# A change to a kernel

A Trainium2 kernel in raw Bass. Each change is traced through the code before it is run; then its result is given, and at the end why.

## The inputs

From the reference program:

~~~python
kernel_name = 'mk_gnn_resnorm_d1_gnn_r8_773186'
_drawn_inputs = setup_inputs
def setup_inputs(seed: int=0):
    np.random.seed(seed)
    _w = jnp.asarray
    def _rec_inputs():
        import jax
        import jax.numpy as jnp
        _gk = jax.random.key(seed)
        x = -0.000202 + 1 * jax.random.normal(jax.random.fold_in(_gk, 1), (6250, 128), jnp.float32)
        _s = jax.random.randint(jax.random.fold_in(_gk, 2), (50000,), 0, 6250, jnp.int32)
        _d = jax.random.randint(jax.random.fold_in(_gk, 3), (50000,), 0, 6250, jnp.int32)
        _loop = jnp.arange(6250, dtype=jnp.int32)
        src = jnp.concatenate([_s, _d, _loop])
        dst = jnp.concatenate([_d, _s, _loop])
        _o = jnp.argsort(dst, stable=True)
        src = src[_o]
        dst = dst[_o]
        edge_type_8 = jax.random.randint(jax.random.fold_in(_gk, 12), (106250,), 0, 8, jnp.int32)
        return (x, src, dst, edge_type_8)
    x, src, dst, edge_type_8 = _rec_inputs()
    def _L0_gnn_setup():
        import jax, jax.numpy as jnp
        import numpy as np
        N = 6250
        E = 200000
        D = 128
        R = 8
        L = 3
        def _rgcn_layer(x, src, dst, edge_type, W, W_root, b):
            n = x.shape[0]
            out = x @ W_root + b
            x_src = x[src]
            for r in range(R):
                mask = (edge_type == r).astype(x.dtype)
                agg = jax.ops.segment_sum(x_src * mask[:, None], dst, num_segments=n)
                cnt = jax.ops.segment_sum(mask, dst, num_segments=n)
                mean = agg / jnp.maximum(cnt, 1.0)[:, None]
                out = out + mean @ W[r]
            return out
        key = jax.random.key(seed)
        ks = jax.random.split(key, 6)
        x = jax.random.normal(ks[0], (N, D), dtype=jnp.float32)
        edge_index = jax.random.randint(ks[1], (2, E), 0, N)
        edge_type = jax.random.randint(ks[2], (E,), 0, R)
        scale = 1.0 / np.sqrt(D)
        Ws = jax.random.normal(ks[3], (L, R, D, D), dtype=jnp.float32) * scale
        W_roots = jax.random.normal(ks[4], (L, D, D), dtype=jnp.float32) * scale
        bs = jnp.zeros((L, D), dtype=jnp.float32)
        return {'x': x, 'edge_index': edge_index, 'edge_type': edge_type, 'Ws': Ws, 'W_roots': W_roots, 'bs': bs}
    _L0_gnn_all = _L0_gnn_setup()
    _L0_gnn_in = {k: v for k, v in _L0_gnn_all.items() if k in ('Ws', 'W_roots', 'bs')}
    del _L0_gnn_all
    return {'x': x, 'src': src, 'dst': dst, 'edge_type_8': edge_type_8, 'L0_gnn_Ws': _L0_gnn_in['Ws'], 'L0_gnn_W_roots': _L0_gnn_in['W_roots'], 'L0_gnn_bs': _L0_gnn_in['bs']}
def setup_inputs(seed=0):
    import zlib
    import numpy as np
    out = dict(_drawn_inputs(seed))
    spreads = {'L0_gnn_bs': (0.0, 0.1)}
    factors = {}
    for name, (base, spread) in spreads.items():
        noise = np.random.default_rng([zlib.crc32(name.encode()), seed]).standard_normal(out[name].shape)
        drawn = base * np.exp(spread * noise) if base else spread * noise
        out[name] = jnp.asarray(drawn.astype(out[name].dtype))
    for name, factor in factors.items():
        out[name] = (out[name] * factor).astype(out[name].dtype)
    return out
~~~

## The kernel

This version passes the check below. Parts that the changes do not touch are left out, as marked.

~~~python
from contextlib import ExitStack
import concourse.bass as bass
from concourse import mybir
F32 = mybir.dt.float32
BF16 = mybir.dt.bfloat16
I32 = mybir.dt.int32
ALU = mybir.AluOpType
ACT = mybir.ActivationFunctionType
AX = mybir.AxisListType
N = 6250
E = 106250
D = 128
R = 8
L = 3
P = 128
EPS = 1e-5
RAW = -(-E // (P * P))
FULL = E // (P * P)
TAIL = (E - FULL * P * P) // P
REST = E - FULL * P * P - TAIL * P
CH = 32
GT = 4
G = CH // GT
PAIR = 2 * GT
NI = -(-E // (P * CH))
assert NI % 2 == 0
NT = NI * CH
WIN = 16
KEYS = R * WIN
BUCKETS = -(-N // WIN)
BWIN = 32
CT = 8
PARTS = 3
NO_TYPE = 2000
BLK = 512
NB = -(-N // BLK)
NS = -(-N // P)
TB = BLK // P
NTAIL = N - (NS - 1) * P
NPAD = N + WIN
BPAD = BUCKETS + BWIN
def rgcn(nc, x, src, dst, typ, Ws, Wr, bs, out, table):
    with ExitStack() as ctx:
        def sb(name, shape, dt):
            return ctx.enter_context(nc.sbuf_tensor(name, shape, dt))
        def sem(name):
            return ctx.enter_context(nc.semaphore(name))
        def pair(name):
            return [sem(f"{name}{i}") for i in range(2)]
        ident = sb("ident", [P, P], F32)
        ident_bf = sb("ident_bf", [P, P], BF16)
        zeros = sb("zeros", [P, P], BF16)
        iota_1 = sb("iota_1", [P, P], F32)
        iota_bf = sb("iota_bf", [P, P, CT], BF16)
# ... lines 55 to 58 left out
        low_bkt = sb("low_bkt", [P, RAW], F32)
        src_t = sb("src_t", [P, RAW * P], I32)
        rel_t = sb("rel_t", [P, RAW * P], F32)
        typ_t = sb("typ_t", [P, RAW * P], F32)
        cell_t = sb("cell_t", [P, RAW * P], BF16)
        brel_t = sb("brel_t", [P, RAW * P], F32)
        rel_k = sb("rel_k", [P, NT], F32)
        brel_k = sb("brel_k", [P, NT + CH], F32)
        crel_k = rel_k
        crel_bf = sb("crel_bf", [P, NT], BF16)
        key = sb("key", [P, NT], F32)
        weight = sb("weight", [P, NT + CH], F32)
        base_f = sb("base_f", [1, RAW * P], F32)
        span_f = sb("span_f", [1, RAW * P], F32)
        bucket_f = brel_k[0:1, 0:NT]
        over_f = key[0:1, :]
        reach_f = weight[0:1, 0:NT]
        first_f = sb("first_f", [1, NI], F32)
        count_k = sb("count_k", [1, NI + 1], I32)
        base_0 = sb("base_0", [1, NT + CH], I32)
        base_k = sb("base_k", [1, NT + CH], I32)
        bucket_0 = sb("bucket_0", [1, NT + CH], I32)
        bucket_k = sb("bucket_k", [1, NT + CH], I32)
        span_i = sb("span_i", [1, 5], I32)
        passes = sb("passes", [1, 2], I32)
        idx = sb("idx", [P, 2, G, GT], I32)
        ring = sb("ring", [P, 2, G, GT, D], F32)
        onehot = sb("onehot", [P, 2, GT, KEYS], F32)
        oh_cell = sb("oh_cell", [P, 2, P, GT], BF16)
        count_cell = sb("count_cell", [P, 2, P, CT], BF16)
        count_bkt = sb("count_bkt", [P, 2, BWIN, CH], BF16)
        oh_cell_t = sb("oh_cell_t", [P, 2, GT * P], BF16)
        oh_bkt = sb("oh_bkt", [P, CH, 2], BF16)
        picked = sb("picked", [P, CH, 2, PARTS], F32)
        sums = sb("sums", [D, 2, R, PAIR, WIN], F32)
        inverse = sb("inverse", [P, BPAD], F32)
        inv_rest = sb("inv_rest", [P, BPAD], F32)
        inv_parts = sb("inv_parts", [P, BPAD, PARTS], BF16)
        with ExitStack() as early:
            def sb_early(name, shape, dt):
                return early.enter_context(nc.sbuf_tensor(name, shape, dt))
# ... lines 100 to 109 left out
        x_rows = out_t[:, :].rearrange("p (t d) -> p t d", d=D)
# ... lines 111 to 119 left out
        ps_a = [ctx.enter_context(nc.psum_tensor(f"ps_a{i}", [P, BLK], F32)) for i in range(2)]
        ps_o = [ctx.enter_context(nc.psum_tensor(f"ps_o{i}", [P, BLK], F32)) for i in range(2)]
        ps_r = [ctx.enter_context(nc.psum_tensor(f"ps_r{i}", [P, BLK], F32)) for i in range(2)]
        ps_c = ps_a
        ps_w = ctx.enter_context(nc.psum_tensor("ps_w", [P, BLK], F32))
        dst_in = sem("dst_in")
        typ_in = sem("typ_in")
        src_in = sem("src_in")
        x_in = sem("x_in")
        w_in = sem("w_in")
        table_in = sem("table_in")
# ... lines 131 to 148 left out
        windows_free = sem("windows_free")
        cell_full = pair("cell_full")
        cell_free = pair("cell_free")
        turned_full = pair("turned_full")
        turned_free = pair("turned_free")
        windows_full = sem("windows_full")
        weights_full = sem("weights_full")
        weights_free = sem("weights_free")
        h_ready = sem("h_ready")
        w_ready = sem("w_ready")
        w_used = sem("w_used")
        root_added = sem("root_added")
        sums_ready = [sem(f"sums_ready_{e}") for e in ("pe", "act")]
        rows_full = pair("rows_full")
        table_ready = sem("table_ready")
        idx_full = [[sem(f"idx_full{h}_{q}") for q in range(G)] for h in range(2)]
        gathered = [[sem(f"gathered{h}_{q}") for q in range(G)] for h in range(2)]
# ... lines 166 to 185 left out
        def take(eng, credit):
            eng.wait_ge(credit, 1)
            eng.sem_inc(credit, -1)
        def load_value(eng, ap, lo, hi, why):
            _, v = nc.values_load_multi_w_load_instructions(
                ap, engines=[eng.engine], min_val=lo, max_val=hi, skip_runtime_bounds_check_because=why)
            return v
        def load_passes(eng):
            return load_value(eng, passes[0:1, 0:1], 1, BUCKETS + 1, "a span of nodes over the window")[0]
        def load_bases(eng, start, n):
            return load_value(eng, base_k[0:1, bass.ds(start, n)], 0, N, "the chip clamps them to N")
        def load_buckets(eng, start, n):
            return load_value(eng, bucket_k[0:1, bass.ds(start, n)], 0, BUCKETS,
                              "the chip clamps them to the number of buckets")
        def block_cols(n):
            return min(BLK, N - n * BLK)
        def tile_rows(n):
            return min(P, N - n * P)
        def blocks_of(n):
            return range(n * TB, min((n + 1) * TB, NS))
        block = ctx.enter_context(nc.Block())
        @block.sync
        def _(sp):
            cut = FULL * P * P
            sp.wait_ge(raw_cleared, 3)
            for raw, flat, landed in ((raw_dst, dst, dst_in), (raw_typ, typ, typ_in), (raw_src, src, src_in)):
                sp.dma_start(raw[:, 0:FULL, :], flat[0:cut].rearrange("(b p e) -> p b e", p=P, e=P))\
# ... lines 213 to 218 left out
                if raw is raw_dst:
                    sp.dma_start(raw[TAIL:TAIL + 1, FULL, REST:P],
                                 flat[E - (P - REST):E].rearrange("(p e) -> p e", p=1)).then_inc(landed, 16)
                    for tile in range(TAIL + 1, NT - FULL * P):
                        sp.dma_start(raw[tile:tile + 1, FULL, :],
                                     flat[E - P:E].rearrange("(p e) -> p e", p=1)).then_inc(landed, 16)
            def load_weights(layer, landed):
                sp.dma_start(w_rel[:, :, :], Ws[bass.ds(layer, 1), :, :, :].rearrange("l r k d -> k (l r) d"))\
                  .then_inc(w_in, 16)
                sp.dma_start(w_root[:, :], Wr[bass.ds(layer, 1), :, :].rearrange("l k d -> (l k) d"))\
                  .then_inc(w_in, 16)
                sp.dma_start(bias[:, :], bs[bass.ds(layer, 1), :].rearrange("l d -> d l"))\
                  .then_inc(w_in, 16)
                sp.wait_ge(w_in, landed)
                sp.sem_inc(w_ready, 1)
            load_weights(0, 48)
            with sp.Fori(1, L) as layer:
                take(sp, w_used)
                load_weights(layer, layer * 48 + 48)
                for n in range(NB):
                    take(sp, rows_full[n % 2])
                    lo, cols = n * BLK, block_cols(n)
                    if cols == BLK:
                        sp.dma_start(table[lo:lo + BLK, :].rearrange("(t p) d -> p t d", p=P),
                                     rows[:, n * TB:(n + 1) * TB, :]).then_inc(table_in, 16)
                    else:
                        sp.dma_start(table[lo:N, :], rows[0:cols, n * TB, :]).then_inc(table_in, 16)
                sp.wait_ge(table_in, layer * (16 * NB))
                sp.sem_inc(table_ready, 1)
            take(sp, h_free)
            whole = (NS - 1) * P
            sp.dma_start(x_again[:, 0:NS - 1, :], x[0:whole, :].rearrange("(t p) d -> p t d", p=P))\
              .then_inc(x_in, 16)
            sp.dma_start(x_again[0:NTAIL, NS - 1, :], x[whole:N, :]).then_inc(x_in, 16)
            for n in range(NB):
                take(sp, out_full)
                lo, cols = n * BLK, block_cols(n)
                if cols == BLK:
                    sp.dma_start(out[lo:lo + BLK, :].rearrange("(t p) d -> p t d", p=P),
                                 rows[:, n * TB:(n + 1) * TB, :]).then_inc(out_in, 16)
                else:
                    sp.dma_start(out[lo:N, :], rows[0:cols, n * TB, :]).then_inc(out_in, 16)
            sp.wait_ge(out_in, 16 * NB)
        @block.gpsimd
        def _(pool):
# ... lines 264 to 272 left out
            def gather_pass(source):
                with pool.Fori(0, NI // 2):
                    for h in range(2):
                        for q in range(G):
                            take(pool, idx_full[h][q])
                            for t in range(GT):
                                nc.gpsimd.indirect_dma_start(
                                    out=ring[:, h, q, t, :], out_offset=None, in_=source,
                                    in_offset=bass.IndirectOffsetOnAxis(ap=idx[:, h, q, t:t + 1], axis=0))\
                                  .then_inc(gathered[h][q], 16)
            take(pool, passes_ready[2])
            count_of = load_passes(pool)
# ... lines 285 to 291 left out
        def _(dve):
            def done(ins):
                ins.then_inc(dve_step, 1)
                dve.wait_ge(dve_step, 1)
                dve.sem_inc(dve_step, -1)
            dve.wait_ge(dst_in, 16 * (4 + NT - FULL * P - TAIL - 1))
            nc.vector.tensor_scalar(bkt_i[:, :, :], raw_dst[:, :, :], WIN.bit_length() - 1, None,
                                    ALU.arith_shift_right)
# ... lines 300 to 327 left out
            for row in (base_f, span_f):
                for b in range(2):
                    lo, hi = b * BLK, min((b + 1) * BLK, RAW * P)
                    take(dve, r_full_dve[b])
                    done(nc.vector.tensor_copy(row[0:1, lo:hi], ps_r[b][0:1, 0:hi - lo]))
                    dve.sem_inc(r_free[b], 1)
            done(nc.vector.tensor_copy(base_0[:, :], base_f[:, 0:NT + CH]))
            nc.vector.tensor_scalar(bucket_0[:, :], base_0[:, :], WIN.bit_length() - 1, None,
                                    ALU.arith_shift_right)
            done(nc.vector.tensor_reduce(span_i[0:1, 0:1], span_f[0:1, :], AX.X, ALU.max))
            done(nc.vector.tensor_scalar(span_i[0:1, 1:2], span_i[0:1, 0:1], WIN.bit_length() - 1, None,
                                         ALU.arith_shift_right))
# ... lines 340 to 357 left out
            counts_of = load_value(dve, passes[0:1, 1:2], 1, BUCKETS, "buckets over a window's")[0]
            def cells(start, q):
                b = q % 2
                take(dve, cell_free[b])
                nc.vector.tensor_tensor(
                    oh_cell[:, b, :, :],
                    cell_t[:, bass.ds(start + q * GT, GT)].unsqueeze(1).broadcast_to([P, P, GT]),
                    iota_bf[:, :, 0:GT], ALU.is_equal).then_inc(cell_full[b], 1)
            def count_cells(unit, g):
                take(dve, count_cell_free[g % 2])
                nc.vector.tensor_tensor(
                    count_cell[:, g % 2, :, :],
                    cell_t[:, bass.ds(unit * CH + g * CT, CT)].unsqueeze(1).broadcast_to([P, P, CT]),
                    iota_bf[:, :, :], ALU.is_equal).then_inc(count_cell_full[g % 2], 1)
            def add_counts(entry, h):
                start = load_value(dve, count_k[0:1, bass.ds(entry, 1)], 0, BUCKETS,
                                   "the chip clamps them to the number of buckets")[0]
                here = inverse[:, bass.ds(start, BWIN)]
                done(nc.vector.tensor_tensor(here, here, ps_c[h][:, 0:BWIN], ALU.add))
                dve.sem_inc(count_free[h], 1)
# ... lines 378 to 410 left out
            take(dve, index_ready)
            done(nc.vector.tensor_copy(src_t[:, NT:NT + 2 * CH], src_t[:, 0:2 * CH]))
            def first_windows():
                nc.vector.tensor_copy(base_k[:, :], base_0[:, :])
                nc.vector.tensor_copy(bucket_k[:, :], bucket_0[:, :])
                nc.vector.tensor_copy(brel_k[:, :], brel_t[:, 0:NT + CH])
                done(nc.vector.tensor_copy(rel_k[:, :], rel_t[:, 0:NT]))
            def next_windows():
                nc.vector.tensor_scalar(base_k[:, :], base_k[:, :], float(WIN), float(N), ALU.add, ALU.min)
                nc.vector.tensor_scalar(bucket_k[:, :], bucket_k[:, :], 1.0, float(BUCKETS), ALU.add, ALU.min)
                nc.vector.tensor_scalar(brel_k[:, :], brel_k[:, :], 1.0, None, ALU.subtract)
                done(nc.vector.tensor_scalar(rel_k[:, :], rel_k[:, :], float(WIN), None, ALU.subtract))
            def weights(start):
                take(dve, weights_full)
                dve.sem_inc(turned_free[(G - 1) % 2], 1)
                done(nc.vector.tensor_tensor(
                    oh_bkt[:, :, 0:2], brel_k[:, bass.ds(start, CH)].unsqueeze(2).broadcast_to([P, CH, 2]),
                    iota_bf[:, 0:2, 0].unsqueeze(1).broadcast_to([P, CH, 2]), ALU.is_equal))
                done(nc.vector.tensor_tensor(
                    picked[:, :, :, :], ps_w[:, 0:CH * 2 * PARTS].rearrange("p (c w k) -> p c w k", w=2, k=PARTS),
                    oh_bkt[:, :, 0:2].unsqueeze(3).broadcast_to([P, CH, 2, PARTS]), ALU.mult))
                dve.sem_inc(weights_free, 1)
                done(nc.vector.tensor_reduce(weight[:, bass.ds(start, CH)],
                                             picked[:, :, :, :].rearrange("p c w k -> p c (w k)"), AX.X, ALU.add))
            def keys():
                done(nc.vector.tensor_tensor(key[:, :], typ_t[:, 0:NT], rel_k[:, :], ALU.add))
                done(nc.vector.scalar_tensor_tensor(key[:, :], rel_k[:, :], 0.0, key[:, :], ALU.is_ge, ALU.mult))
                done(nc.vector.scalar_tensor_tensor(key[:, :], rel_k[:, :], float(WIN), key[:, :],
                                                    ALU.is_lt, ALU.mult))
            def weigh(it, q, t):
                b, col = q % 2, it * CH + (q * GT + t)
                ins = nc.vector.tensor_scalar(
                    onehot[:, b, t, :], iota_1[:, :], key[:, bass.ds(col, 1)],
                    weight[:, bass.ds(col, 1)], ALU.is_equal, ALU.mult)
                if t + 1 == GT:
                    ins.then_inc(oh_full[b], 1)
            def refill(it, h, q):
                take(dve, oh_free[q % 2])
                nc.vector.tensor_copy(idx[:, h, q, :], src_t[:, bass.ds((it + 2) * CH + q * GT, GT)])\
                  .then_inc(idx_full[h][q], 1)
            def add_out(start, q, t):
                b, at = q // 2 % 2, (q % 2 * GT + t) * WIN
                here = out_t[:, bass.ds(start[t], WIN)]
                take(dve, added)
                nc.vector.tensor_tensor(here, here, ps_o[b][:, at:at + WIN], ALU.add).then_inc(added, 1)
            def slot(it, h, q):
                if q < G:
                    refill(it, h, q)
                    cells((it + 1) * CH, q)
                if q >= 2:
                    start = load_bases(dve, it * CH + (q - 2) * GT, GT)
                    if q % 2 == 0:
                        take(dve, o_full[(q - 2) // 2 % 2])
                        dve.sem_inc(sums_free[(q - 2) // 2 % 2], 1)
                for t in range(GT):
                    if q + 2 < G:
                        weigh(it, q + 2, t)
                    if q >= 2:
                        add_out(start, q - 2, t)
                if q >= 2 and q % 2 == 1:
                    dve.wait_ge(added, 1)
                    dve.sem_inc(o_free[(q - 2) // 2 % 2], 1)
            def layer_sums():
                first_windows()
                with dve.Fori(0, count_of):
                    dve.sem_inc(windows_full, 1)
                    keys()
                    for q in range(G):
                        cells(0, q)
                    weights(0)
                    take(dve, root_added)
                    with dve.Fori(0, NI // 2) as two:
                        for h in range(2):
                            it = two * 2 + h
                            for q in range(2):
                                for t in range(GT):
                                    weigh(it, q, t)
                            for q in range(G + 2):
                                slot(it, h, q)
                            weights((it + 1) * CH)
                    take(dve, windows_free)
                    next_windows()
                dve.wait_ge(added, 1)
# ... lines 494 to 507 left out
            def add_residual(n):
                b, part, tiles = n % 2, tile_rows(n * TB), len(blocks_of(n))
                take(dve, r_full_dve[b])
                nc.vector.tensor_tensor(
                    rows[0:part, n * TB:n * TB + tiles, :], x_again[0:part, n * TB:n * TB + tiles, :],
                    ps_r[b][0:part, 0:tiles * D].rearrange("p (t d) -> p t d", d=D), ALU.add)\
                    .then_inc(residual_in, 1)
            def take_stats(n):
                dve.wait_ge(residual_in, n + 1)
                dve.sem_inc(r_free[n % 2], 1)
                for s in blocks_of(n):
                    part = tile_rows(s)
                    ins = nc.vector.bn_stats(stats[0:part, s, :], rows[0:part, s, :])
                ins.then_inc(stats_in, 1)
            def take_moments(n):
                dve.wait_ge(stats_in, n + 1)
                for s in blocks_of(n):
                    part = tile_rows(s)
                    ins = nc.vector.bn_aggr(moments[0:part, s, :], stats[0:part, s, :])
                ins.then_inc(var_ready, 1)
            def invert(n):
                dve.wait_ge(std_ready, n + 1)
                part, lo, hi = tile_rows(n * TB), n * TB, n * TB + len(blocks_of(n))
                nc.vector.reciprocal(rstd[0:part, lo:hi], std[0:part, lo:hi]).then_inc(rstd_ready, 1)
                dve.wait_ge(rstd_ready, n + 1)
                nc.vector.scalar_tensor_tensor(shift[0:part, lo:hi], moments[0:part, lo:hi, 0], -1.0,
                                               rstd[0:part, lo:hi], ALU.mult, ALU.mult)\
                    .then_inc(shift_ready, 1)
            dve.wait_ge(x_in, 64)
            for n in range(NB + 3):
                if n < NB:
# ... lines 539 to 546 left out
        def _(act):
            def done(ins):
                ins.then_inc(act_step, 1)
                act.wait_ge(act_step, 1)
                act.sem_inc(act_step, -1)
            whole = (NS - 1) * P
            act.dma_start(x_rows[:, 0:NS - 1, :], x[0:whole, :].rearrange("(t p) d -> p t d", p=P))\
               .then_inc(x_in, 16)
            act.dma_start(x_rows[0:NTAIL, NS - 1, :], x[whole:N, :]).then_inc(x_in, 16)
            for b in range(2):
                act.sem_inc(a_free[b], 1)
            def to_columns(to):
                for b in range(2):
                    lo, hi = b * BLK, min((b + 1) * BLK, RAW * P)
                    take(act, r_full_act[b])
                    done(nc.scalar.copy(to[:, lo:hi], ps_r[b][:, 0:hi - lo]))
                    act.sem_inc(r_free[b], 1)
# ... lines 564 to 567 left out
            for h in range(2):
                for q in range(G):
                    at = h * CH + q * GT
                    nc.scalar.copy(idx[:, h, q, :], src_t[:, at:at + GT]).then_inc(idx_full[h][q], 1)
            to_columns(rel_t)
            to_columns(typ_t)
# ... lines 574 to 582 left out
            done(nc.scalar.activation(out_t[:, N:NPAD], ident[:, 0:WIN], ACT.Copy, scale=0.0))
            def turned(q):
                b = q % 2
                take(act, r_full_act[b])
                act.sem_inc(cell_free[b], 1)
                take(act, turned_free[b])
                done(nc.scalar.copy(oh_cell_t[:, b, :], ps_r[b][:, :]))
                act.sem_inc(r_free[b], 1)
                act.sem_inc(turned_full[b], 1)
            def evacuate(q):
                a, b, at = q % 2, q // 2 % 2, q % 2 * GT
                take(act, a_full[a])
                act.sem_inc(oh_free[a], 1)
                if q % 2 == 0:
                    take(act, sums_free[b])
                done(nc.scalar.copy(sums[:, b, :, at:at + GT, :].rearrange("p r t w -> p t r w"),
                                    ps_a[a][:, :].rearrange("p (t r w) -> p t r w", r=R, t=GT)))
                act.sem_inc(a_free[a], 1)
                if q % 2 == 1:
                    act.sem_inc(sums_full[b], 1)
            def root_and_sums(last=False):
                for n in range(NB):
                    b, cols = n % 2, block_cols(n)
                    take(act, r_full_act[b])
                    done(nc.scalar.activation(out_t[:, n * BLK:n * BLK + cols], ps_r[b][:, 0:cols],
                                              ACT.Identity, bias=bias[:, 0:1]))
                    act.sem_inc(r_free[b], 1)
                if last:
                    act.sem_inc(h_free, 1)
                with act.Fori(0, count_of):
                    act.sem_inc(root_added, 1)
                    for q in range(G):
                        turned(q)
                    with act.Fori(0, NI):
                        evacuate(0)
                        for q in range(G):
                            if q + 1 < G:
                                evacuate(q + 1)
                            if q >= 1:
                                turned(q - 1)
                        turned(G - 1)
            with act.Fori(0, L - 1):
                root_and_sums()
                take(act, sums_ready[1])
# ... lines 627 to 651 left out
        def _(pe):
            for b in range(2):
                pe.sem_inc(r_free[b], 1)
                pe.sem_inc(sums_free[b], 1)
                pe.sem_inc(o_free[b], 1)
                pe.sem_inc(turned_free[b], 1)
                pe.sem_inc(cell_free[b], 1)
                pe.sem_inc(count_free[b], 1)
            pe.sem_inc(count_cell_free[0], 1)
            pe.sem_inc(weights_free, 1)
            pe.wait_ge(const_ready, 3)
            take(pe, low_ready)
            for cols in (low, high):
# ... lines 665 to 670 left out
            def to_columns(raw):
                for b in range(2):
                    take(pe, r_free[b])
                    for n in range(b * TB, min((b + 1) * TB, RAW)):
                        ins = nc.tensor.transpose(ps_r[b][:, (n - b * TB) * P:(n - b * TB + 1) * P],
                                                  raw[:, n, :], ident[:, :])
                    ins.then_inc(r_full_act[b], 1)
# ... lines 678 to 686 left out
            for b in range(2):
                lo, hi = b * BLK, min((b + 1) * BLK, NT)
                take(pe, r_free[b])
                nc.tensor.matmul(ps_r[b][:, 0:hi - lo], ones[:, :], over_f[:, lo:hi], start=True, stop=True)\
                    .then_inc(r_full_dve[b], 1)
            pe.wait_ge(x_in, 32)
            for n in range(NB):
                b = n % 2
# ... lines 695 to 703 left out
            with pe.Fori(0, counts_of):
# ... lines 705 to 707 left out
                with pe.Fori(0, NI // 2):
                    for h in range(2):
                        take(pe, bkt_full[h])
                        take(pe, count_free[h])
                        for g in range(CH // CT):
# ... lines 713 to 718 left out
                            ins.then_inc(count_cell_free[g % 2], 1)
            def turn(q):
                b = q % 2
                take(pe, cell_full[b])
                take(pe, r_free[b])
                for t in range(GT):
                    ins = nc.tensor.matmul(ps_r[b][:, t * P:(t + 1) * P], oh_cell[:, b, :, t], ident_bf[:, :],
                                           start=True, stop=True)
                ins.then_inc(r_full_act[b], 1)
            def look_up(start, q):
                b = q % 2
                bucket = load_buckets(pe, start + q * GT, GT)
                if q == 0:
                    take(pe, weights_free)
                take(pe, turned_full[b])
                for t in range(GT):
                    at = (q * GT + t) * 2 * PARTS
                    ins = nc.tensor.matmul(ps_w[:, at:at + 2 * PARTS], oh_cell_t[:, b, t * P:(t + 1) * P],
                                           inv_parts[:, bass.ds(bucket[t], 2), :].rearrange("p w k -> p (w k)"),
                                           start=True, stop=True)
                ins.then_inc(turned_free[b] if q + 1 < G else weights_full, 1)
            done_of = pe.alloc_register("gathers_done")
            pe.reg_mov(done_of, 0)
            def sum_edges(h, q, target):
                b = q % 2
                take(pe, oh_full[b])
                take(pe, a_free[b])
                pe.wait_ge(gathered[h][q], target)
                for t in range(GT):
                    ins = nc.tensor.matmul(ps_a[b][:, t * KEYS:(t + 1) * KEYS], ring[:, h, q, t, :],
                                           onehot[:, b, t, :], start=True, stop=True)
                ins.then_inc(a_full[b], 1)
            def apply_types(u):
                b = u % 2
                take(pe, sums_full[b])
                take(pe, o_free[b])
                for r in range(R):
                    ins = nc.tensor.matmul(ps_o[b][:, 0:PAIR * WIN], w_rel[:, r, :],
                                           sums[:, b, r, :, :].rearrange("p t w -> p (t w)"),
                                           start=(r == 0), stop=(r == R - 1))
                ins.then_inc(o_full[b], 1)
            def root_and_sums():
                take(pe, w_ready)
                take(pe, h_ready)
                for n in range(NB):
                    b, cols = n % 2, block_cols(n)
                    take(pe, r_free[b])
                    nc.tensor.matmul(ps_r[b][:, 0:cols], w_root[:, :], h_t[:, n * BLK:n * BLK + cols],
                                     start=True, stop=True).then_inc(r_full_act[b], 1)
                with pe.Fori(0, count_of):
                    take(pe, windows_full)
                    for q in range(G):
                        turn(q)
                        if q > 0:
                            look_up(0, q - 1)
                    look_up(0, G - 1)
                    with pe.Fori(0, NI // 2) as two:
                        pe.reg_add(done_of, done_of, GT * 16)
                        target = pe.snap(done_of)
                        for h in range(2):
                            after = (two * 2 + (h + 1)) * CH
                            sum_edges(h, 0, target)
                            for q in range(G):
                                if q + 1 < G:
                                    sum_edges(h, q + 1, target)
                                if q % 2 == 1:
                                    apply_types(q // 2)
                                if q >= 1:
                                    turn(q - 1)
                                if q >= 2:
                                    look_up(after, q - 2)
                            turn(G - 1)
                            look_up(after, G - 2)
                            look_up(after, G - 1)
                    pe.sem_inc(windows_free, 1)
            with pe.Fori(0, L - 1):
                root_and_sums()
                take(pe, sums_ready[0])
# ... lines 797 to 815 left out
_INS = ["x", "src", "dst", "edge_type_8", "L0_gnn_Ws", "L0_gnn_W_roots", "L0_gnn_bs"]
def kernel(**inputs):
# ... lines 818 to 823 left out
    for name in _INS:
        a = _np.ascontiguousarray(inputs[name])
        arrays[f"in_{name}"] = a
        args.append(nc.dram_tensor(f"in_{name}", a.shape, _mybir.dt.from_np(a.dtype), kind="ExternalInput").ap())
    out = nc.dram_tensor("out_rows", (N, D), F32, kind="ExternalOutput").ap()
    table = nc.dram_tensor("node_table", (N, D), F32, kind="Internal").ap()
# ... lines 830 to 833 left out
~~~

## The check

Each version is built for the chip and then run in the instruction-level simulator with its race detector on. The run must end, and the outputs must be finite and agree with the reference within bounds. A version can fail by a data race, a semaphore race, a deadlock, NaN or inf, wrong values, a read of memory that it has not written, or a refusal by the build. The simulator fills memory that was never written with NaN and refuses most reads of bytes that still belong to an earlier tile. The race detector takes semaphore waits and drains, with what follows from them, as order. Queue order serves between TensorE's matmuls and transposes, except in the row-tile case below; on another engine it does not order a compute instruction's write after an earlier compute instruction's read, whatever the distance. It also counts as data races, when nothing orders them, two engines on one PSUM bank and 32-partition quadrant, reads included; two matmuls from different row tiles of one tiling mode into one bank and quadrant; and two Pool instructions in which different Q7 cores both read or both write the same 16 partitions, the cores being counted from each operand's start partition. A wait on an engine's compute instruction covers its earlier compute instructions. Most reads of SBUF or PSUM bytes last written under another tensor's name are refused, padding included.

## Change 1, to the kernel above

~~~diff
--- before.py
+++ after.py
@@ -21,6 +21,8 @@
 CH = 32
 GT = 4
 G = CH // GT
+LOOK = 4
+AHEAD = 3 * LOOK
 PAIR = 2 * GT
 NI = -(-E // (P * CH))
 assert NI % 2 == 0
@@ -63,11 +65,11 @@
         cell_t = sb("cell_t", [P, RAW * P], BF16)
         brel_t = sb("brel_t", [P, RAW * P], F32)
         rel_k = sb("rel_k", [P, NT], F32)
-        brel_k = sb("brel_k", [P, NT + CH], F32)
+        brel_k = sb("brel_k", [P, NT + AHEAD * GT], F32)
         crel_k = rel_k
         crel_bf = sb("crel_bf", [P, NT], BF16)
         key = sb("key", [P, NT], F32)
-        weight = sb("weight", [P, NT + CH], F32)
+        weight = sb("weight", [P, NT + AHEAD * GT], F32)
         base_f = sb("base_f", [1, RAW * P], F32)
         span_f = sb("span_f", [1, RAW * P], F32)
         bucket_f = brel_k[0:1, 0:NT]
@@ -75,10 +77,10 @@
         reach_f = weight[0:1, 0:NT]
         first_f = sb("first_f", [1, NI], F32)
         count_k = sb("count_k", [1, NI + 1], I32)
-        base_0 = sb("base_0", [1, NT + CH], I32)
-        base_k = sb("base_k", [1, NT + CH], I32)
-        bucket_0 = sb("bucket_0", [1, NT + CH], I32)
-        bucket_k = sb("bucket_k", [1, NT + CH], I32)
+        base_0 = sb("base_0", [1, NT + AHEAD * GT], I32)
+        base_k = sb("base_k", [1, NT + AHEAD * GT], I32)
+        bucket_0 = sb("bucket_0", [1, NT + AHEAD * GT], I32)
+        bucket_k = sb("bucket_k", [1, NT + AHEAD * GT], I32)
         span_i = sb("span_i", [1, 5], I32)
         passes = sb("passes", [1, 2], I32)
         idx = sb("idx", [P, 2, G, GT], I32)
@@ -88,8 +90,8 @@
         count_cell = sb("count_cell", [P, 2, P, CT], BF16)
         count_bkt = sb("count_bkt", [P, 2, BWIN, CH], BF16)
         oh_cell_t = sb("oh_cell_t", [P, 2, GT * P], BF16)
-        oh_bkt = sb("oh_bkt", [P, CH, 2], BF16)
-        picked = sb("picked", [P, CH, 2, PARTS], F32)
+        oh_bkt = sb("oh_bkt", [P, LOOK * GT, 2], BF16)
+        picked = sb("picked", [P, LOOK * GT, 2, PARTS], F32)
         sums = sb("sums", [D, 2, R, PAIR, WIN], F32)
         inverse = sb("inverse", [P, BPAD], F32)
         inv_rest = sb("inv_rest", [P, BPAD], F32)
@@ -121,7 +123,7 @@
         ps_o = [ctx.enter_context(nc.psum_tensor(f"ps_o{i}", [P, BLK], F32)) for i in range(2)]
         ps_r = [ctx.enter_context(nc.psum_tensor(f"ps_r{i}", [P, BLK], F32)) for i in range(2)]
         ps_c = ps_a
-        ps_w = ctx.enter_context(nc.psum_tensor("ps_w", [P, BLK], F32))
+        ps_w = [ctx.enter_context(nc.psum_tensor(f"ps_w{i}", [P, BLK], F32)) for i in range(2)]
         dst_in = sem("dst_in")
         typ_in = sem("typ_in")
         src_in = sem("src_in")
@@ -152,8 +154,9 @@
         turned_full = pair("turned_full")
         turned_free = pair("turned_free")
         windows_full = sem("windows_full")
-        weights_full = sem("weights_full")
-        weights_free = sem("weights_free")
+        weights_full = pair("weights_full")
+        weights_free = pair("weights_free")
+        weights_step = sem("weights_step")
         h_ready = sem("h_ready")
         w_ready = sem("w_ready")
         w_used = sem("w_used")
@@ -222,6 +225,10 @@
                     for tile in range(TAIL + 1, NT - FULL * P):
                         sp.dma_start(raw[tile:tile + 1, FULL, :],
                                      flat[E - P:E].rearrange("(p e) -> p e", p=1)).then_inc(landed, 16)
+            whole = (NS - 1) * P
+            sp.dma_start(x_rows[:, 0:NS - 1, :], x[0:whole, :].rearrange("(t p) d -> p t d", p=P))\
+              .then_inc(x_in, 16)
+            sp.dma_start(x_rows[0:NTAIL, NS - 1, :], x[whole:N, :]).then_inc(x_in, 16)
             def load_weights(layer, landed):
                 sp.dma_start(w_rel[:, :, :], Ws[bass.ds(layer, 1), :, :, :].rearrange("l r k d -> k (l r) d"))\
                   .then_inc(w_in, 16)
@@ -246,7 +253,6 @@
                 sp.wait_ge(table_in, layer * (16 * NB))
                 sp.sem_inc(table_ready, 1)
             take(sp, h_free)
-            whole = (NS - 1) * P
             sp.dma_start(x_again[:, 0:NS - 1, :], x[0:whole, :].rearrange("(t p) d -> p t d", p=P))\
               .then_inc(x_in, 16)
             sp.dma_start(x_again[0:NTAIL, NS - 1, :], x[whole:N, :]).then_inc(x_in, 16)
@@ -331,7 +337,7 @@
                     take(dve, r_full_dve[b])
                     done(nc.vector.tensor_copy(row[0:1, lo:hi], ps_r[b][0:1, 0:hi - lo]))
                     dve.sem_inc(r_free[b], 1)
-            done(nc.vector.tensor_copy(base_0[:, :], base_f[:, 0:NT + CH]))
+            done(nc.vector.tensor_copy(base_0[:, :], base_f[:, 0:NT + AHEAD * GT]))
             nc.vector.tensor_scalar(bucket_0[:, :], base_0[:, :], WIN.bit_length() - 1, None,
                                     ALU.arith_shift_right)
             done(nc.vector.tensor_reduce(span_i[0:1, 0:1], span_f[0:1, :], AX.X, ALU.max))
@@ -413,60 +419,79 @@
             def first_windows():
                 nc.vector.tensor_copy(base_k[:, :], base_0[:, :])
                 nc.vector.tensor_copy(bucket_k[:, :], bucket_0[:, :])
-                nc.vector.tensor_copy(brel_k[:, :], brel_t[:, 0:NT + CH])
+                nc.vector.tensor_copy(brel_k[:, :], brel_t[:, 0:NT + AHEAD * GT])
                 done(nc.vector.tensor_copy(rel_k[:, :], rel_t[:, 0:NT]))
             def next_windows():
                 nc.vector.tensor_scalar(base_k[:, :], base_k[:, :], float(WIN), float(N), ALU.add, ALU.min)
                 nc.vector.tensor_scalar(bucket_k[:, :], bucket_k[:, :], 1.0, float(BUCKETS), ALU.add, ALU.min)
                 nc.vector.tensor_scalar(brel_k[:, :], brel_k[:, :], 1.0, None, ALU.subtract)
                 done(nc.vector.tensor_scalar(rel_k[:, :], rel_k[:, :], float(WIN), None, ALU.subtract))
-            def weights(start):
-                take(dve, weights_full)
-                dve.sem_inc(turned_free[(G - 1) % 2], 1)
-                done(nc.vector.tensor_tensor(
-                    oh_bkt[:, :, 0:2], brel_k[:, bass.ds(start, CH)].unsqueeze(2).broadcast_to([P, CH, 2]),
-                    iota_bf[:, 0:2, 0].unsqueeze(1).broadcast_to([P, CH, 2]), ALU.is_equal))
-                done(nc.vector.tensor_tensor(
-                    picked[:, :, :, :], ps_w[:, 0:CH * 2 * PARTS].rearrange("p (c w k) -> p c w k", w=2, k=PARTS),
-                    oh_bkt[:, :, 0:2].unsqueeze(3).broadcast_to([P, CH, 2, PARTS]), ALU.mult))
-                dve.sem_inc(weights_free, 1)
-                done(nc.vector.tensor_reduce(weight[:, bass.ds(start, CH)],
-                                             picked[:, :, :, :].rearrange("p c w k -> p c (w k)"), AX.X, ALU.add))
+            def which_bucket(start):
+                nc.vector.tensor_tensor(
+                    oh_bkt[:, :, :],
+                    brel_k[:, bass.ds(start, LOOK * GT)].unsqueeze(2).broadcast_to([P, LOOK * GT, 2]),
+                    iota_bf[:, 0:2, 0].unsqueeze(1).broadcast_to([P, LOOK * GT, 2]), ALU.is_equal)\
+                    .then_inc(weights_step, 1)
+            def pick(r):
+                take(dve, weights_full[r])
+                take(dve, weights_step)
+                nc.vector.tensor_tensor(
+                    picked[:, :, :, :],
+                    ps_w[r][:, 0:LOOK * GT * 2 * PARTS].rearrange("p (c w k) -> p c w k", w=2, k=PARTS),
+                    oh_bkt[:, :, :].unsqueeze(3).broadcast_to([P, LOOK * GT, 2, PARTS]), ALU.mult)\
+                    .then_inc(weights_step, 1)
+            def add_parts(start, r):
+                take(dve, weights_step)
+                dve.sem_inc(weights_free[r], 1)
+                nc.vector.tensor_reduce(weight[:, bass.ds(start, LOOK * GT)],
+                                        picked[:, :, :, :].rearrange("p c w k -> p c (w k)"), AX.X, ALU.add)\
+                    .then_inc(weights_step, 1)
             def keys():
                 done(nc.vector.tensor_tensor(key[:, :], typ_t[:, 0:NT], rel_k[:, :], ALU.add))
                 done(nc.vector.scalar_tensor_tensor(key[:, :], rel_k[:, :], 0.0, key[:, :], ALU.is_ge, ALU.mult))
                 done(nc.vector.scalar_tensor_tensor(key[:, :], rel_k[:, :], float(WIN), key[:, :],
                                                     ALU.is_lt, ALU.mult))
-            def weigh(it, q, t):
-                b, col = q % 2, it * CH + (q * GT + t)
+            def weigh(first, q, t):
+                b, col = q % 2, first + (q * GT + t)
                 ins = nc.vector.tensor_scalar(
                     onehot[:, b, t, :], iota_1[:, :], key[:, bass.ds(col, 1)],
                     weight[:, bass.ds(col, 1)], ALU.is_equal, ALU.mult)
                 if t + 1 == GT:
                     ins.then_inc(oh_full[b], 1)
-            def refill(it, h, q):
+            def refill(first, q):
                 take(dve, oh_free[q % 2])
-                nc.vector.tensor_copy(idx[:, h, q, :], src_t[:, bass.ds((it + 2) * CH + q * GT, GT)])\
-                  .then_inc(idx_full[h][q], 1)
+                nc.vector.tensor_copy(idx[:, q // G, q % G, :],
+                                      src_t[:, bass.ds(first + (2 * CH + q * GT), GT)])\
+                  .then_inc(idx_full[q // G][q % G], 1)
             def add_out(start, q, t):
                 b, at = q // 2 % 2, (q % 2 * GT + t) * WIN
                 here = out_t[:, bass.ds(start[t], WIN)]
                 take(dve, added)
                 nc.vector.tensor_tensor(here, here, ps_o[b][:, at:at + WIN], ALU.add).then_inc(added, 1)
-            def slot(it, h, q):
-                if q < G:
-                    refill(it, h, q)
-                    cells((it + 1) * CH, q)
+            def slot(first, q):
+                looks = q % LOOK == 0 and q < 2 * G
+                at, r = first + (q + AHEAD - 2 * LOOK) * GT, q // LOOK % 2
+                if q < 2 * G:
+                    refill(first, q)
+                    cells(first + AHEAD * GT, q)
+                if looks:
+                    which_bucket(at)
                 if q >= 2:
-                    start = load_bases(dve, it * CH + (q - 2) * GT, GT)
+                    start = load_bases(dve, first + (q - 2) * GT, GT)
                     if q % 2 == 0:
                         take(dve, o_full[(q - 2) // 2 % 2])
                         dve.sem_inc(sums_free[(q - 2) // 2 % 2], 1)
                 for t in range(GT):
-                    if q + 2 < G:
-                        weigh(it, q + 2, t)
+                    if q + 2 < 2 * G:
+                        weigh(first, q + 2, t)
                     if q >= 2:
                         add_out(start, q - 2, t)
+                    if looks and t == 0:
+                        pick(r)
+                    if looks and t == 2:
+                        add_parts(at, r)
+                if looks:
+                    take(dve, weights_step)
                 if q >= 2 and q % 2 == 1:
                     dve.wait_ge(added, 1)
                     dve.sem_inc(o_free[(q - 2) // 2 % 2], 1)
@@ -475,19 +500,24 @@
                 with dve.Fori(0, count_of):
                     dve.sem_inc(windows_full, 1)
                     keys()
-                    for q in range(G):
+                    for q in range(AHEAD):
                         cells(0, q)
-                    weights(0)
+                        if q == LOOK:
+                            which_bucket(0)
+                            pick(1)
+                            add_parts(0, 1)
+                            take(dve, weights_step)
                     take(dve, root_added)
                     with dve.Fori(0, NI // 2) as two:
-                        for h in range(2):
-                            it = two * 2 + h
-                            for q in range(2):
-                                for t in range(GT):
-                                    weigh(it, q, t)
-                            for q in range(G + 2):
-                                slot(it, h, q)
-                            weights((it + 1) * CH)
+                        first = two * (2 * CH)
+                        for q in range(2):
+                            for t in range(GT):
+                                weigh(first, q, t)
+                        for q in range(2 * G + 2):
+                            slot(first, q)
+                    for r in range(2):
+                        take(dve, weights_full[r])
+                        dve.sem_inc(weights_free[r], 1)
                     take(dve, windows_free)
                     next_windows()
                 dve.wait_ge(added, 1)
@@ -549,10 +579,6 @@
                 ins.then_inc(act_step, 1)
                 act.wait_ge(act_step, 1)
                 act.sem_inc(act_step, -1)
-            whole = (NS - 1) * P
-            act.dma_start(x_rows[:, 0:NS - 1, :], x[0:whole, :].rearrange("(t p) d -> p t d", p=P))\
-               .then_inc(x_in, 16)
-            act.dma_start(x_rows[0:NTAIL, NS - 1, :], x[whole:N, :]).then_inc(x_in, 16)
             for b in range(2):
                 act.sem_inc(a_free[b], 1)
             def to_columns(to):
@@ -611,16 +637,16 @@
                     act.sem_inc(h_free, 1)
                 with act.Fori(0, count_of):
                     act.sem_inc(root_added, 1)
-                    for q in range(G):
+                    for q in range(AHEAD):
                         turned(q)
-                    with act.Fori(0, NI):
+                    with act.Fori(0, NI // 2):
                         evacuate(0)
-                        for q in range(G):
-                            if q + 1 < G:
+                        for q in range(2 * G):
+                            if q + 1 < 2 * G:
                                 evacuate(q + 1)
                             if q >= 1:
                                 turned(q - 1)
-                        turned(G - 1)
+                        turned(2 * G - 1)
             with act.Fori(0, L - 1):
                 root_and_sums()
                 take(act, sums_ready[1])
@@ -657,8 +683,8 @@
                 pe.sem_inc(turned_free[b], 1)
                 pe.sem_inc(cell_free[b], 1)
                 pe.sem_inc(count_free[b], 1)
+                pe.sem_inc(weights_free[b], 1)
             pe.sem_inc(count_cell_free[0], 1)
-            pe.sem_inc(weights_free, 1)
             pe.wait_ge(const_ready, 3)
             take(pe, low_ready)
             for cols in (low, high):
@@ -725,27 +751,30 @@
                     ins = nc.tensor.matmul(ps_r[b][:, t * P:(t + 1) * P], oh_cell[:, b, :, t], ident_bf[:, :],
                                            start=True, stop=True)
                 ins.then_inc(r_full_act[b], 1)
-            def look_up(start, q):
-                b = q % 2
+            def look_up(start, q, odd):
+                b, r = q % 2, (q // LOOK + odd) % 2
                 bucket = load_buckets(pe, start + q * GT, GT)
-                if q == 0:
-                    take(pe, weights_free)
+                if q % LOOK == 0:
+                    take(pe, weights_free[r])
                 take(pe, turned_full[b])
                 for t in range(GT):
-                    at = (q * GT + t) * 2 * PARTS
-                    ins = nc.tensor.matmul(ps_w[:, at:at + 2 * PARTS], oh_cell_t[:, b, t * P:(t + 1) * P],
+                    at = (q % LOOK * GT + t) * 2 * PARTS
+                    ins = nc.tensor.matmul(ps_w[r][:, at:at + 2 * PARTS], oh_cell_t[:, b, t * P:(t + 1) * P],
                                            inv_parts[:, bass.ds(bucket[t], 2), :].rearrange("p w k -> p (w k)"),
                                            start=True, stop=True)
-                ins.then_inc(turned_free[b] if q + 1 < G else weights_full, 1)
+                ins.then_inc(turned_free[b], 1)
+                if q % LOOK == LOOK - 1:
+                    nc.tensor.matmul(ps_w[r][:, BLK - 1:BLK], zeros[:, :], zeros[:, 0:1], start=True, stop=True)\
+                        .then_inc(weights_full[r], 1)
             done_of = pe.alloc_register("gathers_done")
             pe.reg_mov(done_of, 0)
-            def sum_edges(h, q, target):
+            def sum_edges(q, target):
                 b = q % 2
                 take(pe, oh_full[b])
                 take(pe, a_free[b])
-                pe.wait_ge(gathered[h][q], target)
+                pe.wait_ge(gathered[q // G][q % G], target)
                 for t in range(GT):
-                    ins = nc.tensor.matmul(ps_a[b][:, t * KEYS:(t + 1) * KEYS], ring[:, h, q, t, :],
+                    ins = nc.tensor.matmul(ps_a[b][:, t * KEYS:(t + 1) * KEYS], ring[:, q // G, q % G, t, :],
                                            onehot[:, b, t, :], start=True, stop=True)
                 ins.then_inc(a_full[b], 1)
             def apply_types(u):
@@ -767,29 +796,28 @@
                                      start=True, stop=True).then_inc(r_full_act[b], 1)
                 with pe.Fori(0, count_of):
                     take(pe, windows_full)
-                    for q in range(G):
+                    for q in range(AHEAD):
                         turn(q)
                         if q > 0:
-                            look_up(0, q - 1)
-                    look_up(0, G - 1)
+                            look_up(0, q - 1, 1)
+                    look_up(0, AHEAD - 1, 1)
                     with pe.Fori(0, NI // 2) as two:
                         pe.reg_add(done_of, done_of, GT * 16)
                         target = pe.snap(done_of)
-                        for h in range(2):
-                            after = (two * 2 + (h + 1)) * CH
-                            sum_edges(h, 0, target)
-                            for q in range(G):
-                                if q + 1 < G:
-                                    sum_edges(h, q + 1, target)
-                                if q % 2 == 1:
-                                    apply_types(q // 2)
-                                if q >= 1:
-                                    turn(q - 1)
-                                if q >= 2:
-                                    look_up(after, q - 2)
-                            turn(G - 1)
-                            look_up(after, G - 2)
-                            look_up(after, G - 1)
+                        after = two * (2 * CH) + AHEAD * GT
+                        sum_edges(0, target)
+                        for q in range(2 * G):
+                            if q + 1 < 2 * G:
+                                sum_edges(q + 1, target)
+                            if q % 2 == 1:
+                                apply_types(q // 2)
+                            if q >= 1:
+                                turn(q - 1)
+                            if q >= 2:
+                                look_up(after, q - 2, 0)
+                        turn(2 * G - 1)
+                        look_up(after, 2 * G - 2, 0)
+                        look_up(after, 2 * G - 1, 0)
                     pe.sem_inc(windows_free, 1)
             with pe.Fori(0, L - 1):
                 root_and_sums()
~~~

### Trace

1. Hunks in order.
- `LOOK = 4`, `AHEAD = 12` are added.
- `brel_k`, `weight`, `base_0`, `base_k`, `bucket_0`, `bucket_k` go from NT + CH to NT + AHEAD * GT columns.
- `oh_bkt` and `picked` shrink from 32 to 16 tiles.
- `ps_w` becomes two PSUM tensors.
- `weights_full` and `weights_free` become pairs; `weights_step` is new.
- The `x_rows` DMAs move from the ACT queue to SP.
- `weights` splits into `which_bucket`, `pick`, `add_parts`; `slot` runs over 2*G steps.
- ACT evacuation runs NI // 2 loops of 16, with a prologue of 12 turns.
- PE seeds `weights_free[b]`; `look_up` chooses a bank and adds a zero matmul; its main loop loses the h split.

2. Sizes. E = 106250 gives NI = 26, NT = 832, RAW * P = 896, G = 8. AHEAD * GT = 48, so the widened rows hold 880. `base_f[:, 0:880]` and `brel_t[:, 0:880]` fit 896. Columns 864..879 are newly read. They come from rows 96..111 of the last raw block, which no flat load fills; columns 832..863 come from rows 64..95 of the same block and were read already. SP waits `raw_cleared` for 3 before filling, and the transposes use `raw[:, n, :]` whole. The clearing lines are left out, but both column ranges have the same source. SBUF shrinks: growth is 128 bytes for two F32 tensors and 256 for four rows; `picked` alone loses 384 and `oh_bkt` 64.

3. Indices in the main loop. Last `first` = 12 * 64 = 768. `cells` reaches 768 + 48 + 60 + 4 = 880 of 896. `look_up(after, 15, 0)` reaches 816 + 60 + 4 = 880 of `bucket_k`. `which_bucket(at)`, q = 12, is 768 + 64 = 832 to 848. `refill` ends at 768 + 64 + 60 + 4 = 896 of `src_t`. `load_bases`, q = 17, ends at 832. All are inside.

4. Do the bank choices of PE and DVE agree? Prologue look-ups have r = (q//4 + 1) % 2: tiles 0..15 in bank 1, 16..31 in bank 0, 32..47 in bank 1. DVE's prologue picks bank 1 for tiles 0..15. Slot 0 picks bank 0 at first + 16; slot 4 picks bank 1 at first + 32. PE loop look-ups q 0..3 put first + 48 in bank 0, picked at slot 8; q 4..7 put first + 64 in bank 1, picked at slot 12. q 8..11 put first + 80 in bank 0, the next loop's slot 0 (first' + 16); q 12..15 put first + 96 in bank 1, the next slot 4. They agree on first, middle and last trips. After the last trip one full group remains in each bank, and `for r in range(2): take(dve, weights_full[r])` with `sem_inc(weights_free[r], 1)` drains both.

5. Are weights ready when `weigh` reads them? Slot q weighs group q + 2. Prologue tiles 0..15 serve groups 0..3, up to slot 1. Slot 0 writes 16..31, and `if looks: take(dve, weights_step)` ends it; group 4 (tile 16) is read at slot 2. Slots 4, 8 likewise precede slots 6, 10. Slot 12 writes first + 64..79, read by the next loop's groups 0..3. While slot 0 writes 16..31, its weigh reads 8..11, disjoint. Rewriting tiles in the next pass follows `next_windows`' `done`, which covers earlier DVE reads.

6. Scratch on DVE. `which_bucket` increments `weights_step`, `pick` takes and increments, `add_parts` takes and increments, the slot takes. The value alternates 1, 0 and all increments are DVE's. `oh_bkt` is rewritten only after the closing take, which covers `pick`; `picked` only after `add_parts` completed. No DVE read-after-write relies on queue order. `added` is a separate chain.

7. PSUM race? `ps_w[r]` is read by `pick` after `weights_full[r]`, attached to `nc.tensor.matmul(ps_w[r][:, BLK - 1:BLK], ...)`. The Trainium skill says matmuls complete in program order, so the four look-ups before it are covered. The bank is written again only after `weights_free[r]`, incremented after the take that waits for `pick`. The zero matmul hits column 511, outside 0:96; its start clears written bits of the bank, not data, per the Trainium skill's PSUM page, and nothing accumulates there. Its [P, P] weights and [P, 1] moving operand are legal BF16. The writer of `zeros` is in left-out lines. Printed banks are 2 + 2 + 2 + 2 = 8, exactly what exists.

8. `turned_free`: seeded once per b; each look-up returns one on its own last matmul, so DVE's old return for q = 7 is no longer needed. Takes and returns balance: 12 + 13 * 16 turns on DVE, PE and ACT alike. 12 is even, so parities carry into the loop.

9. Deadlock in the prologue? DVE blocks in `pick(1)` after cells 4. PE issues turn(4) before look_up(3), and cells 4 exists. look_up(3) needs turned(3), which needs look_up(1)'s return: available. `weights_full[1]` rises, DVE goes on, `weights_free[1]` returns for look_up(8). look_up(4) uses bank 0's seed. Closed.

10. Deadlock in the loop? PE trip 2's look_up(0) takes `weights_free[0]`, given at slot 0, whose bank was filled before. Trip 6's look_up(4) needs slot 4, already fillable. Slot 8 needs look_up(3), in PE trip 5, needing weigh 6 (slot 4) and cells up to slot 4. Trip 10's look_up(8) needs slot 8. Slot 12 needs look_up(7), in trip 9, needing weigh 10 (slot 8) and o_free from slot 7. Trip 14's look_up(12) needs slot 12. Every edge points backwards.

11. The vanished h boundary. At slot 8, `oh_free[0]` comes from evacuate(8), ACT trip 7, needing sum_edges(8) with weigh 8 from slot 6 and `sums_free[0]` from slot 6 (u = 2). Slot 6's o_full needs apply_types(2) in PE trip 5, already fed. `onehot[b]` is rewritten in slot q after `refill` took `oh_free[b]`; slots 14 and 15 take it for the next loop's groups 0 and 1. 16 takes match 16 evacuations. `gathered[q // G][q % G]` keeps the 64 per loop target, and Pool walks the same order.

12. `x_rows` on SP. `x_in` still gets 32 before PE's `wait_ge(x_in, 32)`, and 64 before DVE's wait; the second pair follows `h_free`, so cannot meet PE's wait early. `whole` is now defined earlier in SP. Does ACT's write of `out_t[:, N:NPAD]` meet the DMA into tile 48? The lines before it are partly left out (PE transposes wait x_in, then ACT evacuates); whether ACT names `whole` in unseen lines also cannot be told. The old DMA had no wait at all, so nothing ordered before it is lost.

13. The end of a pass. The slot 17 wait on `added`, the drained pairs and `windows_free` precede `next_windows`; PE has finished loading `bucket_k` by then. The next pass starts with both `weights_free` at 1 and `weights_step` at 0.

14. No fault found. The riskiest access is DVE's read of `ps_w[r]` in `pick` beside PE's refill of that bank, closed by `take(pe, weights_free[r])` against the increment in `add_parts`. Residual risk lies in left-out users of moved names. The forecast is a pass.

Verdict before the run: it passes the check (chance of passing: 86 in 100).

### Result

The version passed the check.

## Why change 1 passed

A near version failed with a data race:

~~~text
PsumBankConflict: PSUM bank conflict (core 0): DVE READ(ps_w) and the earlier PE WRITE(ps_w) both use PSUM bank 6, partitions 0-31, and nothing orders them: the earlier instruction is PE instruction #1113 and engine DVE is only synchronized with PE instructions through #1097.
Prior Instruction I-7090 :  PE Matmult out=[dt.float32@ps_w_set+66:[[512, 128], [1, 6]]] in=[dt.bfloat16@inv_parts_set:R[PE_tmp_7088][[1269, 128], [1, 6]], dt.bfloat16@oh_cell_t_set+384:[[1024, 128], [1, 128]]] start_tensor_calc=True stop_tensor_calc=True tile_size=(128, 128) tile_position=(0, 0)  update:S[turned_free0]++1
[cut]
~~~

From that version to this one:

~~~diff
--- before.py
+++ after.py
@@ -124,5 +124,5 @@
         ps_r = [ctx.enter_context(nc.psum_tensor(f"ps_r{i}", [P, BLK], F32)) for i in range(2)]
         ps_c = ps_a
-        ps_w = ctx.enter_context(nc.psum_tensor("ps_w", [P, BLK], F32))
+        ps_w = [ctx.enter_context(nc.psum_tensor(f"ps_w{i}", [P, BLK], F32)) for i in range(2)]
         dst_in = sem("dst_in")
         typ_in = sem("typ_in")
@@ -436,8 +436,7 @@
                 take(dve, weights_full[r])
                 take(dve, weights_step)
-                at = r * LOOK * GT * 2 * PARTS
                 nc.vector.tensor_tensor(
                     picked[:, :, :, :],
-                    ps_w[:, at:at + LOOK * GT * 2 * PARTS].rearrange("p (c w k) -> p c w k", w=2, k=PARTS),
+                    ps_w[r][:, 0:LOOK * GT * 2 * PARTS].rearrange("p (c w k) -> p c w k", w=2, k=PARTS),
                     oh_bkt[:, :, :].unsqueeze(3).broadcast_to([P, LOOK * GT, 2, PARTS]), ALU.mult)\
                     .then_inc(weights_step, 1)
@@ -760,11 +759,11 @@
                 take(pe, turned_full[b])
                 for t in range(GT):
-                    at = ((r * LOOK + q % LOOK) * GT + t) * 2 * PARTS
-                    ins = nc.tensor.matmul(ps_w[:, at:at + 2 * PARTS], oh_cell_t[:, b, t * P:(t + 1) * P],
+                    at = (q % LOOK * GT + t) * 2 * PARTS
+                    ins = nc.tensor.matmul(ps_w[r][:, at:at + 2 * PARTS], oh_cell_t[:, b, t * P:(t + 1) * P],
                                            inv_parts[:, bass.ds(bucket[t], 2), :].rearrange("p w k -> p (w k)"),
                                            start=True, stop=True)
                 ins.then_inc(turned_free[b], 1)
                 if q % LOOK == LOOK - 1:
-                    nc.tensor.matmul(ps_w[:, BLK - 1:BLK], zeros[:, :], zeros[:, 0:1], start=True, stop=True)\
+                    nc.tensor.matmul(ps_w[r][:, BLK - 1:BLK], zeros[:, :], zeros[:, 0:1], start=True, stop=True)\
                         .then_inc(weights_full[r], 1)
             done_of = pe.alloc_register("gathers_done")
~~~

The place that could most easily break is `ps_w`. PE now fills one group of look-ups while DVE's `pick` reads another, where the old `weights` read everything after `weights_full` and PE waited on `weights_free` before writing again. What keeps it right is `ps_w = [ctx.enter_context(nc.psum_tensor(f"ps_w{i}", [P, BLK], F32)) for i in range(2)]`: groups r = 0 and r = 1 lie in separate PSUM banks, and each bank changes hands only through `weights_full[r]` and `weights_free[r]`.

The near version kept one tensor and split it by column, `at = r * LOOK * GT * 2 * PARTS`. Its two halves used disjoint columns of one bank. The message names that: a DVE read of `ps_w` and PE Matmult I-7090 writing `ps_w_set+66`, both in bank 6, partitions 0-31, DVE synchronized only through PE #1097 and the write being #1113. Offset 66 is tile 11 of the r = 0 half (columns 0 to 95), so the read was likely of the r = 1 half, columns 96 to 191.

The deciding rule, in the check, the message and the Trainium skill's PSUM page, is that two engines may not use one bank and quadrant unordered, whatever the columns.

On a chip. No chip run of this version is shown, and a pass in the simulator leaves that open.

The trace in hindsight. The forecast was right. Step 7 decided it: the reads and refills of `ps_w[r]` are ordered per bank, and the printed banks add to eight; step 4 supplies the agreement on r. Step 7 never says that PE writes the other group during `pick`, the very overlap that makes a second bank necessary.

Step 2's sum holds: the widening is 48 - 32 = 16 columns of 4 bytes, 64 bytes each, so 128 for two and 256 for four, and "`picked` alone loses 384" also holds (16 * 2 * 3 * 4). Step 1 has one false count: "`slot` runs over 2*G steps", where the code has `for q in range(2 * G + 2)`, 18 slots; step 3 uses q = 17 rightly, so nothing rests on the slip.

Steps 2, 7 and 12 rest partly on left-out lines: clearing of the raw block, writing of `zeros`, ACT's use of `whole`. The pass settles these for the simulator.

To carry over. When a change lets PE fill one half of a PSUM buffer while DVE reads the other, check that the halves are in different banks or 32-partition quadrants, not just different columns, and that waits order each half's change of hands both ways, as those on `weights_full[r]` and `weights_free[r]` do here.
